# A change to a kernel

A Trainium2 kernel in Tile for eight cores. Each change is traced through the code before it is run; then its result is given, and at the end why.

## The inputs

From the reference program:

~~~python
kernel_name = 'mk_xattn_ffn_d1_seqx_r4_959b85'
~~~

The reference program's inputs, by name, type and shape, before any split over the cores:

~~~text
x: bfloat16 [4, 512, 256]
ctx_512: bfloat16 [4, 1024, 128]
L0_xattn_Wk: bfloat16 [256, 256]
L0_xattn_bk: bfloat16 [256]
L0_xattn_Wq: bfloat16 [256, 256]
L0_xattn_bq: bfloat16 [256]
L0_xattn_Wv: bfloat16 [256, 256]
L0_xattn_bv: bfloat16 [256]
L0_xattn_Wck: bfloat16 [128, 256]
L0_xattn_bck: bfloat16 [256]
L0_xattn_Wcq: bfloat16 [256, 256]
L0_xattn_bcq: bfloat16 [256]
L0_xattn_Wcv: bfloat16 [128, 256]
L0_xattn_bcv: bfloat16 [256]
L0_xattn_Wp: bfloat16 [256, 256]
L0_xattn_bp: bfloat16 [256]
L0_ffn_router_scale: bfloat16 [256]
L0_ffn_router_w: bfloat16 [256, 8]
L0_ffn_gating_w: bfloat16 [8, 2, 512, 256]
L0_ffn_linear_w: bfloat16 [8, 512, 256]
L0_ffn_per_expert_scale: bfloat16 [8]
~~~

## The kernel

This version passes the check below.

~~~python
from concourse import bass, mybir
from concourse.kernels.custom_comms.mesh import tile_mesh_allgather_device
from concourse.kernels.custom_comms.operand import get_peer_info
from concourse.libnrt import PhysicalAddress
F32 = mybir.dt.float32
BF = mybir.dt.bfloat16
HF = mybir.dt.float16
U32 = mybir.dt.uint32
AF = mybir.ActivationFunctionType
ALU = mybir.AluOpType
AX = mybir.AxisListType
GROUPS = [list(range(8))]
BIG = 65504.0
SHIFT_SELF = 2.0
SHIFT_CROSS = 6.0
def input_shard_spec():
    return {
        "x": (("core_a", "core_b"), None, None),
        "ctx_512": (("core_a", "core_b"), None, None),
        "L0_ffn_gating_w": (("core_a", "core_b", "hbm"), None, None, None),
    }
def peers_of(arm):
    chip = [PhysicalAddress(arm.pa.node_id, arm.pa.rid, pnc) for pnc in range(8)]
    pas = sorted(chip, key=lambda pa: pa.to_logical())
    rank = [pa.pnc for pa in pas].index(arm.pa.pnc)
    return rank, pas
def bc(ap, dim, n):
    if not isinstance(ap, bass.AP):
        ap = ap[:]
    ap = ap.unsqueeze(dim)
    sh = list(ap.shape)
    sh[dim] = n
    return ap.broadcast_to(sh)
def kernel(tc, ins, outs):
    nc = tc.nc
    out = outs[0]
    PE, V, S, G = nc.tensor, nc.vector, nc.scalar, nc.gpsimd
    pid = nc.partition_id()
    r = pid % 2
    L = lambda n: ins["L0_xattn_" + n]
    FW = lambda n: ins["L0_ffn_" + n]
    with (
        tc.sbuf_pool(name="c", bufs=1) as c,
        tc.sbuf_pool(name="p", bufs=4) as pp,
        tc.psum_pool(name="ps", bufs=2) as psp,
        tc.psum_pool(name="pa", bufs=2) as pap,
        tc.psum_pool(name="pm", bufs=2) as pmp,
        tc.manual_schedule(engines={mybir.EngineType.PE, mybir.EngineType.Activation}),
    ):
        def slot(dt=F32):
            return psp.tile([128, 2, 512 if dt == F32 else 1024], dt, name="s" + str(dt)[-2:], tag="s")
        def misc(dt=F32):
            return pmp.tile([128, 512 if dt == F32 else 1024], dt, name="m" + str(dt)[-2:], tag="m")
        x_sb = c.tile([128, 4, 256], BF, name="x_sb")
        xv = ins["x"][0].rearrange("(t p) d -> p t d", p=128)
        ctx_sb = c.tile([128, 8, 128], BF, name="ctx_sb")
        W = {}
        for nm in ("Wk", "Wq", "Wcq", "Wck", "Wv", "Wcv", "Wp"):
            W[nm] = c.tile([128, L(nm).shape[0] // 128, 256], BF, name=nm)
        vecs = c.tile([16, 128], BF, name="vecs")
        def ldw(eng, nm):
            eng.dma_start(out=W[nm][:], in_=L(nm).rearrange("(k p) n -> p k n", p=128))
        def ldv(eng, i, t):
            eng.dma_start(out=vecs[2 * i:2 * i + 2, :], in_=t.rearrange("(k p) -> k p", p=128))
        nc.sync.dma_start(out=x_sb[:, 0:2], in_=xv[:, 0:2])
        nc.scalar.dma_start(out=x_sb[:, 2:4], in_=xv[:, 2:4])
        ldw(nc.sync, "Wq")
        ldw(nc.scalar, "Wk")
        nc.sync.dma_start(out=ctx_sb[:], in_=ins["ctx_512"][0].rearrange("(p t) d -> p t d", p=128))
        ldv(nc.scalar, 0, L("bq"))
        ldv(nc.scalar, 1, L("bk"))
        ldv(nc.sync, 2, L("bcq"))
        ldv(nc.sync, 3, L("bck"))
        ldw(nc.sync, "Wck")
        ldw(nc.sync, "Wv")
        ldw(nc.sync, "Wcq")
        ldw(nc.sync, "Wcv")
        ldv(nc.sync, 4, FW("router_scale"))
        ldv(nc.sync, 5, L("bv"))
        ldv(nc.sync, 6, L("bcv"))
        gw = c.tile([128, 8, 256], BF, name="gw")
        nc.sync.dma_start(out=gw[:], in_=FW("gating_w")[0].rearrange("g (b p) d -> p (g b) d", p=128))
        ldw(nc.sync, "Wp")
        xo = c.tile([128, 2, 256], BF, name="xo")
        xov = ins["x"][0].rearrange("(c p two) d -> two p c d", two=2, p=128)
        nc.sync.dma_start(out=xo[:], in_=xov[bass.ds(r, 1)].squeeze(0))
        bpb = c.tile([128, 256], BF, name="bpb")
        nc.sync.dma_start(out=bpb[:], in_=bc(L("bp"), 0, 128))
        pes = c.tile([128, 8], BF, name="pes")
        nc.sync.dma_start(out=pes[:], in_=bc(FW("per_expert_scale"), 0, 128))
        rw = c.tile([128, 2, 8], BF, name="rw")
        nc.sync.dma_start(out=rw[:], in_=FW("router_w").rearrange("(k p) e -> p k e", p=128))
        lw = c.tile([128, 8, 4, 256], BF, name="lw")
        for e in range(0, 8, 2):
            nc.sync.dma_start(out=lw[:, e:e + 2], in_=FW("linear_w")[e:e + 2].rearrange("e (b p) d -> p e b d", p=128))
        half = c.tile([128, 4], F32, name="half")
        G.memset(half[:], -0.5)
        idf = c.tile([128, 128], F32, name="idf")
        G.memset(idf[:], 1.0)
        G.affine_select(out=idf[:], in_=idf[:], pattern=[[-1, 128]], compare_op=ALU.is_equal, fill=0.0, base=0,
                        channel_multiplier=1)
        identh = c.tile([128, 128], HF, name="identh")
        V.tensor_copy(out=identh[:], in_=idf[:])
        ident = c.tile([128, 128], BF, name="ident")
        V.tensor_copy(out=ident[:], in_=idf[:])
        hmask = c.tile([128, 8], F32, name="hmask")
        V.tensor_reduce(out=hmask[:], in_=idf[:].rearrange("p (h s) -> p h s", s=16), axis=AX.X, op=ALU.add)
        hmf = c.tile([128, 8, 128], HF, name="hmf")
        S.copy(out=hmf[:], in_=bc(hmask[:], 2, 128))
        msk = c.tile([128, 64], HF, name="msk")
        psA = [c.tile([128, 4, 256], HF, name=f"psA{i}") for i in range(4)]
        psB = [c.tile([128, 2, 512], HF, name=f"psB{i}") for i in range(4)]
        va = c.tile([128, 4, 16, 17], HF, name="va")
        vca = c.tile([128, 8, 16, 17], HF, name="vca")
        io8 = c.tile([128, 8], F32, name="io8")
        def late_consts():
            tri = c.tile([128, 128], F32, name="tri")
            G.memset(tri[:], BIG)
            G.affine_select(out=tri[:], in_=tri[:], pattern=[[1, 128]], compare_op=ALU.is_ge, fill=0.0, base=0,
                            channel_multiplier=-1)
            G.tensor_copy(out=msk[:], in_=tri[:, bass.ds(r, 64, step=2)])
            G.memset(va[:, :, :, 16:17], 1.0)
            for t in psA:
                G.memset(t[:, :, 0:64], 0.0)
            G.memset(vca[:, :, :, 16:17], 1.0)
            for t in psB:
                G.memset(t[:, :, 0:64], 0.0)
            G.iota(io8[:], pattern=[[1, 8]], base=0, channel_multiplier=0, allow_small_or_imprecise_dtypes=True)
        def ln_stats(src_list, nm):
            n = len(src_list)
            st = c.tile([128, n, 6], F32, name=nm + "st")
            mv = c.tile([128, n, 2], F32, name=nm + "mv")
            rs = c.tile([128, n], F32, name=nm + "rs")
            ve = c.tile([128, n], F32, name=nm + "ve")
            for t in range(n):
                V.bn_stats(out=st[:, t], in_=src_list[t])
            for t in range(n):
                V.bn_aggr(out=mv[:, t], in_=st[:, t])
            V.tensor_scalar(out=ve[:], in0=mv[:, :, 1], scalar1=1e-5, scalar2=None, op0=ALU.add)
            G.tensor_tensor(out=rs[:], in0=ve[:], in1=half[:, 0:n], op=ALU.pow)
            return mv, rs
        ln1 = [ln_stats([x_sb[:, 2 * hf + t] for t in range(2)], "l1%d" % hf) for hf in range(2)]
        late_consts()
        vps = misc(BF)
        PE.transpose(vps[:, 0:8], vecs[0:8, :], ident[0:8, 0:8])
        vec = c.tile([128, 8], F32, name="vec")
        ctxT = c.tile([128, 1024], BF, name="ctxT")
        qT = {"s": c.tile([128, 2, 256], HF, name="qTs"), "c": c.tile([128, 2, 256], HF, name="qTc")}
        qz = {"s": c.tile([128, 2, 8, 256], HF, name="qzs"), "c": c.tile([128, 2, 8, 256], HF, name="qzc")}
        kT = c.tile([128, 2, 512], HF, name="kT")
        kcT = c.tile([128, 2, 1024], HF, name="kcT")
        xn = c.tile([128, 4, 256], HF, name="xn")
        xnT = c.tile([128, 2, 512], HF, name="xnT")
        V.tensor_copy(out=vec[:], in_=vps[:, 0:8])
        def norm_half(hf):
            mv, rs = ln1[hf]
            for t in range(2):
                V.tensor_scalar(out=xn[:, 2 * hf + t], in0=x_sb[:, 2 * hf + t], scalar1=mv[:, t, 0:1],
                                scalar2=rs[:, t:t + 1], op0=ALU.subtract, op1=ALU.mult)
        def xT_half(hf):
            xps = misc(HF)
            for t in range(2):
                for kc in range(2):
                    PE.transpose(xps[:, kc * 256 + t * 128:kc * 256 + t * 128 + 128],
                                 xn[:, 2 * hf + t, kc * 128:(kc + 1) * 128], identh[:])
            V.tensor_copy(out=xnT[:, :, hf * 256:hf * 256 + 256],
                          in_=xps[:, 0:512].rearrange("p (k t) -> p k t", k=2))
        def proj_q(nm, ct, ch, meng):
            b0 = 0 if nm == "s" else 4
            qp = misc()
            for kc in range(2):
                PE.matmul(qp[:, 0:128], lhsT=W["Wq" if nm == "s" else "Wcq"][:, kc, ct * 128:(ct + 1) * 128],
                          rhs=xnT[:, kc, bass.ds(r + ch * 256, 128, step=2)], start=kc == 0, stop=kc == 1)
            V.tensor_scalar(out=qT[nm][:, ct, ch * 128:ch * 128 + 128], in0=qp[:, 0:128],
                            scalar1=vec[:, b0 + ct:b0 + ct + 1], scalar2=None, op0=ALU.add)
            meng.tensor_tensor(out=qz[nm][:, ct, :, ch * 128:ch * 128 + 128],
                               in0=bc(qT[nm][:, ct, ch * 128:ch * 128 + 128], 1, 8), in1=hmf[:], op=ALU.mult)
        def proj_k(ct, hf, eng):
            kp = misc()
            for kc in range(2):
                PE.matmul(kp[:, 0:256], lhsT=W["Wk"][:, kc, ct * 128:(ct + 1) * 128],
                          rhs=xnT[:, kc, hf * 256:hf * 256 + 256], start=kc == 0, stop=kc == 1)
            o = kT[:, ct, hf * 256:hf * 256 + 256]
            if eng is V:
                V.tensor_scalar(out=o, in0=kp[:, 0:256], scalar1=vec[:, 2 + ct:3 + ct], scalar2=None, op0=ALU.add)
            else:
                S.activation(out=o, in_=kp[:, 0:256], func=AF.Identity, bias=vec[:, 2 + ct:3 + ct])
        def proj_kc(ct, hf, eng):
            kp = misc()
            PE.matmul(kp[:], lhsT=W["Wck"][:, 0, ct * 128:(ct + 1) * 128], rhs=ctxT[:, hf * 512:(hf + 1) * 512],
                      start=True, stop=True)
            o = kcT[:, ct, hf * 512:(hf + 1) * 512]
            if eng is V:
                V.tensor_scalar(out=o, in0=kp[:], scalar1=vec[:, 6 + ct:7 + ct], scalar2=None, op0=ALU.add)
            else:
                S.activation(out=o, in_=kp[:], func=AF.Identity, bias=vec[:, 6 + ct:7 + ct])
        def proj_v(t0):
            vp = misc()
            for t in range(2):
                for kc in range(2):
                    PE.matmul(vp[:, t * 256:(t + 1) * 256], lhsT=xnT[:, kc, (t0 + t) * 128:(t0 + t + 1) * 128],
                              rhs=W["Wv"][:, kc], start=(kc == 0 and t == 0), stop=kc == 1, skip_group_check=True)
            V.tensor_copy(out=va[:, t0:t0 + 2, :, 0:16], in_=vp[:].rearrange("p (t h d) -> p t h d", t=2, d=16))
        def proj_vc(t):
            vp = misc()
            for j in range(2):
                PE.matmul(vp[:, j * 256:(j + 1) * 256], lhsT=ctxT[:, (t + j) * 128:(t + j + 1) * 128],
                          rhs=W["Wcv"][:, 0], start=j == 0, stop=True, skip_group_check=True)
            V.tensor_copy(out=vca[:, t:t + 2, :, 0:16], in_=vp[:].rearrange("p (t h d) -> p t h d", t=2, d=16))
        norm_half(0)
        xT_half(0)
        proj_q("s", 0, 0, V)
        proj_k(0, 0, S)
        cps = pap.tile([128, 1024], BF, name="cps", tag="av")
        for t in range(8):
            PE.transpose(cps[:, t * 128:(t + 1) * 128], ctx_sb[:, t], ident[:])
        S.copy(out=ctxT[:], in_=cps[:])
        proj_q("s", 1, 0, V)
        proj_k(1, 0, S)
        norm_half(1)
        def bg_front():
            proj_kc(0, 0, S)
            yield
            proj_q("c", 0, 0, V)
            yield
            proj_kc(0, 1, V)
            yield
            proj_v(0)
            yield
            proj_vc(0)
            yield
            proj_vc(2)
            yield
            proj_vc(4)
            yield
            proj_vc(6)
            yield
            xT_half(1)
            yield
            proj_q("c", 1, 0, V)
            yield
            proj_kc(1, 0, V)
            yield
            proj_kc(1, 1, V)
            yield
        def bg_late():
            for ct in range(2):
                proj_q("s", ct, 1, G)
                yield
                proj_k(ct, 1, V)
                yield
            proj_v(2)
            yield
            for ct in range(2):
                proj_q("c", ct, 1, G)
                yield
        gmine = c.tile([128, 2048], BF, name="gmine")
        gT = c.tile([128, 8, 2048], BF, name="gT")
        res = c.tile([128, 2, 256], F32, name="res")
        rws = c.tile([128, 2, 2, 8], BF, name="rws")
        def bg_w():
            for kc in range(2):
                gp = misc(BF)
                for b in range(8):
                    PE.transpose(gp[:, b * 128:b * 128 + 128], gw[:, b, kc * 128:(kc + 1) * 128], ident[:])
                V.tensor_copy(out=gmine[:, kc * 1024:(kc + 1) * 1024], in_=gp[:])
                yield
            tile_mesh_allgather_device(tc, gT[:], gmine[:], "R p f -> S p R f", replica_groups=GROUPS)
            vps = misc(BF)
            PE.transpose(vps[:, 0:16], vecs[0:16, :], ident[0:16, 0:16])
            vecb = c.tile([128, 6], BF, name="vecb")
            V.tensor_copy(out=vecb[:], in_=vps[:, 8:14])
            rwf = c.tile([128, 2, 8], F32, name="rwf")
            V.tensor_tensor(out=rwf[:], in0=rw[:], in1=bc(vecb[:, 0:2], 2, 8), op=ALU.mult)
            V.tensor_copy(out=rws[:, :, 0], in_=rwf[:])
            V.tensor_tensor(out=rws[:, :, 1], in0=rwf[:], in1=rws[:, :, 0], op=ALU.subtract)
            for ch in range(2):
                G.tensor_tensor(out=res[:, ch], in0=xo[:, ch], in1=bpb[:], op=ALU.add)
            yield
            rp = misc()
            for j in range(4):
                PE.matmul(rp[:, 0:256], lhsT=vecb[:, 2 + j:3 + j].broadcast_to([128, 128]), rhs=W["Wp"][:, j % 2],
                          start=j == 0, stop=j == 3)
            for ch in range(2):
                V.tensor_tensor(out=res[:, ch], in0=res[:, ch], in1=rp[:, 0:256], op=ALU.add)
            yield
        def score(dst, nm, kt, h, k0, q0, n):
            ct, hh = h // 8, h % 8
            PE.matmul(dst, lhsT=kt[:, ct, k0 * 128:(k0 + 1) * 128], rhs=qz[nm][:, ct, hh, q0:q0 + n], start=True,
                      stop=True, skip_group_check=True)
        class Acc:
            def __init__(self, vt):
                self.t = pap.tile([128, 16, 17], F32, name="av", tag="av")
                self.vt, self.first = vt, True
            def run(self, jobs):
                for h, P, kb in jobs:
                    PE.matmul(self.t[:, h, :], lhsT=P, rhs=self.vt[:, kb, h, :], start=self.first, stop=True,
                              skip_group_check=True)
                    self.first = False
        def do_exp(o, i, shift):
            S.activation(out=o, in_=i, func=AF.Exp, scale=0.25, bias=-shift)
        def domask(pt, n):
            dv = pt[:, :, 64:192].rearrange("p h (a b) -> p h a b", a=2)
            V.tensor_tensor(out=dv, in0=dv, in1=bc(bc(msk[:], 1, 2), 1, n), op=ALU.min)
        def unit_selfA(u):
            sl = slot()
            pt = psA[u % 4]
            hs = range(4 * u, 4 * u + 4)
            for i, h in enumerate(hs):
                o = (i % 2) * 192
                score(sl[:, i // 2, o:o + 64], "s", kT, h, 1, 64, 64)
                score(sl[:, i // 2, o + 64:o + 192], "s", kT, h, 0, 0, 128)
            do_exp(pt[:, :, 64:256].rearrange("p (a b) c -> p a b c", a=2),
                   sl[:, :, 0:384].rearrange("p a (b c) -> p a b c", b=2), SHIFT_SELF)
            domask(pt, 4)
            return [(h, pt[:, i, 128 * j:128 * j + 128], 1 - j) for i, h in enumerate(hs) for j in range(2)]
        def unit_selfB(u):
            sl = slot()
            pt = psB[u % 4]
            hs = range(2 * u, 2 * u + 2)
            for i, h in enumerate(hs):
                score(sl[:, i, 0:64], "s", kT, h, 3, 192, 64)
                score(sl[:, i, 64:192], "s", kT, h, 2, 128, 128)
                score(sl[:, i, 192:320], "s", kT, h, 0, 128, 128)
                score(sl[:, i, 320:448], "s", kT, h, 1, 128, 128)
            do_exp(pt[:, :, 64:512], sl[:, :, 0:448], SHIFT_SELF)
            domask(pt, 2)
            return [(h, pt[:, i, 128 * j:128 * j + 128], kb) for i, h in enumerate(hs)
                    for j, kb in enumerate((3, 2, 0, 1))]
        def unit_cross(ch, h):
            sl = slot()
            for k in range(8):
                score(sl[:, k // 4, (k % 4) * 128:(k % 4) * 128 + 128], "c", kcT, h, k, ch * 128, 128)
            pt = pp.tile([128, 2, 512], HF, name="pc")
            do_exp(pt[:], sl[:], SHIFT_CROSS)
            return [(h, pt[:, k // 4, (k % 4) * 128:(k % 4) * 128 + 128], k) for k in range(8)]
        def normalize(acc, nm):
            rc = c.tile([128, 16], F32, name="rc" + nm)
            y = c.tile([128, 16, 16], F32, name="y" + nm)
            V.reciprocal(out=rc[:], in_=acc.t[:, :, 16])
            V.tensor_tensor(out=y[:], in0=acc.t[:, :, 0:16], in1=bc(rc[:], 2, 16), op=ALU.mult)
            return y
        x2 = c.tile([128, 2, 256], F32, name="x2")
        fT = c.tile([128, 2, 256], HF, name="fT")
        fL = c.tile([128, 2, 256], HF, name="fL")
        xs = c.tile([128, 8, 2, 128], HF, name="xs")
        fin = c.tile([128, 2, 256], BF, name="fin")
        lnf, cws = {}, {}
        def post(ch, ys, yc):
            n = str(ch)
            Q0 = ch * 128
            y = c.tile([128, 256], F32, name="y" + n)
            V.tensor_tensor(out=y[:], in0=ys[:].rearrange("p a b -> p (a b)"),
                            in1=yc[:].rearrange("p a b -> p (a b)"), op=ALU.add)
            yield
            yT = c.tile([128, 2, 256], BF, name="yT" + n)
            yp = misc()
            for kc in range(2):
                PE.transpose(yp[:, kc * 128:(kc + 1) * 128], y[:, kc * 128:(kc + 1) * 128], idf[:])
            V.tensor_copy(out=yT[:, 0], in_=yp[:, 0:256])
            V.tensor_tensor(out=yT[:, 1], in0=yp[:, 0:256], in1=yT[:, 0], op=ALU.subtract)
            yield
            op = misc()
            for j in range(4):
                PE.matmul(op[:, 0:256], lhsT=yT[:, j // 2, (j % 2) * 128:(j % 2) * 128 + 128], rhs=W["Wp"][:, j % 2],
                          start=j == 0, stop=j == 3)
            V.tensor_tensor(out=x2[:, ch], in0=op[:, 0:256], in1=res[:, ch], op=ALU.add)
            mv, rs = ln_stats([x2[:, ch]], "l2" + n)
            xf = c.tile([128, 256], F32, name="xf" + n)
            V.tensor_scalar(out=xf[:], in0=x2[:, ch], scalar1=mv[:, 0, 0:1], scalar2=rs[:, 0:1], op0=ALU.subtract,
                            op1=ALU.mult)
            lnf[ch] = (mv, rs)
            yield
            fp = misc()
            for kc in range(2):
                PE.transpose(fp[:, kc * 128:kc * 128 + 128], xf[:, kc * 128:(kc + 1) * 128], idf[:])
            fpv = fp[:, 0:256].rearrange("p (a b) -> p a b", a=2)
            V.tensor_copy(out=fT[:, :, Q0:Q0 + 128], in_=fpv)
            V.tensor_tensor(out=fL[:, :, Q0:Q0 + 128], in0=fpv, in1=fT[:, :, Q0:Q0 + 128], op=ALU.subtract)
            yield
        def router(ch):
            n = str(ch)
            Q0 = ch * 128
            mv, rs = lnf[ch]
            lp = misc()
            for j in range(4):
                PE.matmul(lp[:, 0:16], lhsT=(fT, fL)[j // 2][:, j % 2, Q0:Q0 + 128],
                          rhs=rws[:, j % 2].rearrange("p a b -> p (a b)"), start=j == 0, stop=j == 3)
            ms = c.tile([128, 2], F32, name="ms" + n)
            V.tensor_tensor(out=ms[:, 0:1], in0=rs[:], in1=rs[:], op=ALU.mult)
            V.tensor_tensor(out=ms[:, 0:1], in0=ms[:, 0:1], in1=mv[:, :, 1], op=ALU.mult)
            V.tensor_scalar(out=ms[:, 0:1], in0=ms[:, 0:1], scalar1=1e-6, scalar2=None, op0=ALU.add)
            G.tensor_tensor(out=ms[:, 1:2], in0=ms[:, 0:1], in1=half[:, 0:1], op=ALU.pow)
            lg2 = c.tile([128, 2, 8], F32, name="lg2" + n)
            lg = c.tile([128, 8], F32, name="lg" + n)
            V.tensor_copy(out=lg2[:], in_=lp[:, 0:16].rearrange("p (b e) -> p b e", b=2))
            V.tensor_tensor(out=lg[:], in0=lg2[:, 0], in1=lg2[:, 1], op=ALU.add)
            mx = c.tile([128, 8], F32, name="mx" + n)
            mi = c.tile([128, 8], U32, name="mi" + n)
            mif = c.tile([128, 2], F32, name="mif" + n)
            V.max(out=mx[:], in_=lg[:])
            dd = c.tile([128, 1], F32, name="dd" + n)
            V.tensor_tensor(out=dd[:], in0=mx[:, 0:1], in1=mx[:, 1:2], op=ALU.subtract)
            V.tensor_tensor(out=dd[:], in0=dd[:], in1=ms[:, 1:2], op=ALU.mult)
            V.max_index(out=mi[:], in_max=mx[:], in_values=lg[:])
            V.tensor_copy(out=mif[:], in_=mi[:, 0:2])
            yield
            yield
            th = c.tile([128, 1], F32, name="th" + n)
            S.activation(out=th[:], in_=dd[:], func=AF.Tanh, scale=1.0 / 32.0)
            c2 = c.tile([128, 2], F32, name="c2" + n)
            V.tensor_scalar(out=c2[:, 0:1], in0=th[:], scalar1=0.5, scalar2=0.5, op0=ALU.mult, op1=ALU.add)
            V.tensor_scalar(out=c2[:, 1:2], in0=th[:], scalar1=-0.5, scalar2=0.5, op0=ALU.mult, op1=ALU.add)
            oh = c.tile([128, 2, 8], F32, name="oh" + n)
            for k in range(2):
                V.tensor_scalar(out=oh[:, k], in0=io8[:], scalar1=mif[:, k:k + 1], scalar2=c2[:, k:k + 1],
                                op0=ALU.is_equal, op1=ALU.mult)
            cwf = c.tile([128, 8], F32, name="cwf" + n)
            V.tensor_tensor(out=cwf[:], in0=oh[:, 0], in1=oh[:, 1], op=ALU.add)
            if ch == 1:
                cw = c.tile([128, 8], F32, name="cw" + n)
                V.tensor_tensor(out=cw[:], in0=cwf[:], in1=pes[:], op=ALU.mult)
                cws[ch] = cw
                yield
                return
            cw = c.tile([128, 8], BF, name="cw" + n)
            V.tensor_tensor(out=cw[:], in0=cwf[:], in1=pes[:], op=ALU.mult)
            yield
            yield
            for e0 in (0, 4):
                cb = misc()
                for e in range(4):
                    PE.matmul(cb[:, e * 128:e * 128 + 128], lhsT=cw[:, e0 + e:e0 + e + 1].broadcast_to([128, 128]),
                              rhs=ident[:], start=True, stop=True, skip_group_check=True)
                V.tensor_tensor(out=xs[:, e0:e0 + 4], in0=bc(fT[:, :, 0:128], 1, 4),
                                in1=bc(cb[:].rearrange("p (e t) -> p e t", e=4), 2, 2), op=ALU.mult)
                yield
        def gate(dst, e, g, hb, ch, first):
            for kc in range(2):
                w0 = kc * 1024 + g * 512 + hb * 128
                PE.matmul(dst, lhsT=gT[:, e, w0:w0 + 128],
                          rhs=xs[:, e, kc] if (g == 1 and ch == 0) else fT[:, kc, ch * 128:(ch + 1) * 128],
                          start=(kc == 0 and first), stop=kc == 1, skip_group_check=True)
        NBG = 6
        GA = c.tile([128, NBG, 2, 4, 128], BF, name="GA")
        def gates_bg(g):
            for e in range(NBG):
                for hp in range(2):
                    gb = misc()
                    for b in range(2):
                        gate(gb[:, b * 128:(b + 1) * 128], e, g, 2 * hp + b, 0, b == 0)
                    V.tensor_copy(out=GA[:, e, g, 2 * hp:2 * hp + 2],
                                  in_=gb[:, 0:256].rearrange("p (a b) -> p a b", a=2))
                    yield
        def gates_direct(e, ch):
            gp = slot()
            for g in range(2):
                for hb in range(4):
                    gate(gp[:, g, hb * 128:(hb + 1) * 128], e, g, hb, ch, hb == 0)
            ge = pp.tile([128, 512], BF, name="ge")
            S.activation(out=ge[:], in_=gp[:, 0], func=AF.Gelu_apprx_tanh)
            a2 = pp.tile([128, 4, 128], BF, name="a2")
            V.tensor_tensor(out=a2[:].rearrange("p a b -> p (a b)"), in0=gp[:, 1], in1=ge[:], op=ALU.mult)
            return a2
        def down(dst, at, e, first, last):
            for hb in range(4):
                PE.matmul(dst, lhsT=at[:, hb], rhs=lw[:, e, hb], start=(first and hb == 0), stop=(last and hb == 3),
                          skip_group_check=True)
        def run(*gens):
            for g in gens:
                yield from g
        def step():
            next(bg[0], None)
        def postA():
            for _ in post(0, ys["s0"], ys["c0"]):
                yield
                yield
            g0, rt = gates_bg(0), router(0)
            for _ in rt:
                next(g0, None)
                next(g0, None)
                yield
            for i, _ in enumerate(run(g0, gates_bg(1))):
                if i % 2:
                    yield
        units = [("s0", lambda u=u: unit_selfA(u)) for u in range(4)]
        units += [("c0", lambda h=h: unit_cross(0, h)) for h in range(16)]
        units += [("s1", lambda u=u: unit_selfB(u)) for u in range(8)]
        units += [("c1", lambda h=h: unit_cross(1, h)) for h in range(16)]
        bg = [run(bg_front(), bg_w(), bg_late())]
        n_unit = 0
        acc, cur, ys = None, None, {}
        def retire(p):
            nonlocal acc, cur
            key, js = p
            if key != cur:
                if cur is not None:
                    ys[cur] = normalize(acc, cur)
                    if cur == "c0":
                        for _ in bg[0]:
                            pass
                        bg[0] = postA()
                acc, cur = Acc(va if key[0] == "s" else vca), key
            acc.run(js)
        fifo = []
        for key, fn in units:
            fifo.append((key, fn()))
            n_unit += 1
            for _ in range(2 if n_unit <= 4 else 1):
                step()
            if len(fifo) > 2:
                retire(fifo.pop(0))
        for p in fifo:
            retire(p)
        ys["c1"] = normalize(acc, "c1")
        for _ in bg[0]:
            pass
        pB, rB = post(1, ys["s1"], ys["c1"]), router(1)
        next(pB)
        oA = pap.tile([128, 256], F32, name="oA", tag="av")
        at = c.tile([128, NBG, 4, 128], BF, name="at")
        gel = c.tile([128, NBG, 4, 128], BF, name="gel")
        for e in range(0, NBG, 2):
            S.activation(out=gel[:, e:e + 2], in_=GA[:, e:e + 2, 0], func=AF.Gelu_apprx_tanh)
        a6 = gates_direct(6, 0)
        next(pB)
        a7 = gates_direct(7, 0)
        next(pB)
        for e in range(0, NBG, 2):
            V.tensor_tensor(out=at[:, e:e + 2], in0=GA[:, e:e + 2, 1], in1=gel[:, e:e + 2], op=ALU.mult)
        for e in range(4):
            down(oA[:], at[:, e], e, e == 0, False)
        next(pB)
        down(oA[:], at[:, 4], 4, False, False)
        down(oA[:], at[:, 5], 5, False, False)
        prev = gates_direct(0, 1)
        next(rB)
        down(oA[:], a6, 6, False, False)
        down(oA[:], a7, 7, False, True)
        V.tensor_tensor(out=fin[:, 0], in0=oA[:], in1=x2[:, 0], op=ALU.add)
        accB = x2[:, 1]
        for e in range(8):
            nxt = gates_direct(e + 1, 1) if e < 7 else None
            if e == 0:
                for _ in rB:
                    pass
            ob = misc()
            down(ob[:, 0:256], prev, e, True, True)
            o = fin[:, 1] if e == 7 else c.tile([128, 256], F32, name=f"accB{e % 2}")[:]
            V.scalar_tensor_tensor(out=o, in0=ob[:, 0:256], scalar=cws[1][:, e:e + 1], in1=accB, op0=ALU.mult,
                                   op1=ALU.add)
            accB, prev = o, nxt
        recv = c.tile([128, 2, 8, 256], BF, name="recv")
        ov = out.rearrange("b (c p two) d -> c p b two d", two=2, p=128)
        with tc.collective(replica_groups=GROUPS, shared_outs=[recv[:]], sems=2) as cc:
            for arm in tc.SwitchCoreId([mybir.EngineType.Pool, mybir.EngineType.SP]):
                rank, pas = peers_of(arm)
                if rank:
                    info = get_peer_info(pas[rank], pas[0])
                    for ch in range(2):
                        cc.remote_dma(recv[:, ch, rank], fin[:, ch], remote_sem=cc.sems[ch], pid=info.peer_pid,
                                      routing_id=info.peer_routing_id, dma_engine_mask=info.peer_dma_mask)
                else:
                    cc.wait_entry_barrier(synchronizes=[recv[:]])
                    inc = sum(bin(get_peer_info(pas[q], pas[0]).peer_dma_mask).count("1") for q in range(1, 8))
                    for ch in range(2):
                        nc.sync.dma_start(out=ov[ch, :, 0, 0], in_=fin[:, ch])
                        cc.wait_inc(cc.sems[ch], inc, acquire=[recv[:]])
                        nc.sync.dma_start(out=ov[ch, :, 0, 1], in_=recv[:, ch, 1])
                        nc.sync.dma_start(out=ov[ch, :, 1:4],
                                          in_=recv[:, ch, 2:8].rearrange("p (b two) d -> p b two d", two=2))
~~~

## The check

Each version is built for the chip and then run in the instruction-level simulator with its race detector on. The run must end, and the outputs must be finite and agree with the reference within bounds. A version can fail by a data race, a semaphore race, a deadlock, NaN or inf, wrong values, a read of memory that it has not written, or a refusal by the build. The simulator fills memory that was never written with NaN and refuses most reads of bytes that still belong to an earlier tile. Tile gives a tile its slot at its first write; tiles of one tag take their slots in the order in which the code first writes them, while other ready work may be reordered; a deadlock over slots is found when the kernel is built. The race detector takes semaphore waits and drains, with what follows from them, as order. Queue order serves between TensorE's matmuls and transposes, except in the row-tile case below; on another engine it does not order a compute instruction's write after an earlier compute instruction's read, whatever the distance. It also counts as data races, when nothing orders them, two engines on one PSUM bank and 32-partition quadrant, reads included; two matmuls from different row tiles of one tiling mode into one bank and quadrant; and two Pool instructions in which different Q7 cores both read or both write the same 16 partitions, the cores being counted from each operand's start partition. A wait on an engine's compute instruction covers its earlier compute instructions. Most reads of SBUF or PSUM bytes last written under another tensor's name are refused, padding included.

## Change 1, to the kernel above

~~~diff
--- before.py
+++ after.py
@@ -76,14 +76,15 @@
         ldw(nc.sync, "Wcq")
         ldw(nc.sync, "Wcv")
         ldv(nc.sync, 4, FW("router_scale"))
-        ldv(nc.sync, 5, L("bv"))
-        ldv(nc.sync, 6, L("bcv"))
         gw = c.tile([128, 8, 256], BF, name="gw")
         nc.sync.dma_start(out=gw[:], in_=FW("gating_w")[0].rearrange("g (b p) d -> p (g b) d", p=128))
         ldw(nc.sync, "Wp")
         xo = c.tile([128, 2, 256], BF, name="xo")
         xov = ins["x"][0].rearrange("(c p two) d -> two p c d", two=2, p=128)
         nc.sync.dma_start(out=xo[:], in_=xov[bass.ds(r, 1)].squeeze(0))
+        bvb = c.tile([128, 2, 256], BF, name="bvb")
+        nc.scalar.dma_start(out=bvb[:, 0], in_=bc(L("bv"), 0, 128))
+        nc.scalar.dma_start(out=bvb[:, 1], in_=bc(L("bcv"), 0, 128))
         bpb = c.tile([128, 256], BF, name="bpb")
         nc.sync.dma_start(out=bpb[:], in_=bc(L("bp"), 0, 128))
         pes = c.tile([128, 8], BF, name="pes")
@@ -95,18 +96,23 @@
             nc.sync.dma_start(out=lw[:, e:e + 2], in_=FW("linear_w")[e:e + 2].rearrange("e (b p) d -> p e b d", p=128))
         half = c.tile([128, 4], F32, name="half")
         G.memset(half[:], -0.5)
-        idf = c.tile([128, 128], F32, name="idf")
-        G.memset(idf[:], 1.0)
-        G.affine_select(out=idf[:], in_=idf[:], pattern=[[-1, 128]], compare_op=ALU.is_equal, fill=0.0, base=0,
+        def eye(dt, nm):
+            t = c.tile([128, 128], dt, name=nm)
+            G.memset(t[:], 1.0)
+            G.affine_select(out=t[:], in_=t[:], pattern=[[-1, 128]], compare_op=ALU.is_equal, fill=0.0, base=0,
+                            channel_multiplier=1)
+            return t
+        hmask = c.tile([128, 8], HF, name="hmask")
+        G.memset(hmask[:], 1.0)
+        G.affine_select(out=hmask[:], in_=hmask[:], pattern=[[-16, 8]], compare_op=ALU.is_ge, fill=0.0, base=0,
                         channel_multiplier=1)
-        identh = c.tile([128, 128], HF, name="identh")
-        V.tensor_copy(out=identh[:], in_=idf[:])
-        ident = c.tile([128, 128], BF, name="ident")
-        V.tensor_copy(out=ident[:], in_=idf[:])
-        hmask = c.tile([128, 8], F32, name="hmask")
-        V.tensor_reduce(out=hmask[:], in_=idf[:].rearrange("p (h s) -> p h s", s=16), axis=AX.X, op=ALU.add)
+        G.affine_select(out=hmask[:], in_=hmask[:], pattern=[[16, 8]], compare_op=ALU.is_ge, fill=0.0, base=15,
+                        channel_multiplier=-1)
+        identh = eye(HF, "identh")
+        ident = eye(BF, "ident")
         hmf = c.tile([128, 8, 128], HF, name="hmf")
         S.copy(out=hmf[:], in_=bc(hmask[:], 2, 128))
+        idf = c.tile([128, 128], F32, name="idf")
         msk = c.tile([128, 64], HF, name="msk")
         psA = [c.tile([128, 4, 256], HF, name=f"psA{i}") for i in range(4)]
         psB = [c.tile([128, 2, 512], HF, name=f"psB{i}") for i in range(4)]
@@ -114,6 +120,7 @@
         vca = c.tile([128, 8, 16, 17], HF, name="vca")
         io8 = c.tile([128, 8], F32, name="io8")
         def late_consts():
+            G.tensor_copy(out=idf[:], in_=ident[:])
             tri = c.tile([128, 128], F32, name="tri")
             G.memset(tri[:], BIG)
             G.affine_select(out=tri[:], in_=tri[:], pattern=[[1, 128]], compare_op=ALU.is_ge, fill=0.0, base=0,
@@ -194,36 +201,38 @@
                 V.tensor_scalar(out=o, in0=kp[:], scalar1=vec[:, 6 + ct:7 + ct], scalar2=None, op0=ALU.add)
             else:
                 S.activation(out=o, in_=kp[:], func=AF.Identity, bias=vec[:, 6 + ct:7 + ct])
+        def ev_v(dst, vp, i):
+            V.tensor_tensor(out=dst, in0=vp[:].rearrange("p (t h d) -> p t h d", t=2, d=16),
+                            in1=bc(bvb[:, i].rearrange("p (h d) -> p h d", d=16), 1, 2), op=ALU.add)
         def proj_v(t0):
             vp = misc()
             for t in range(2):
                 for kc in range(2):
                     PE.matmul(vp[:, t * 256:(t + 1) * 256], lhsT=xnT[:, kc, (t0 + t) * 128:(t0 + t + 1) * 128],
                               rhs=W["Wv"][:, kc], start=(kc == 0 and t == 0), stop=kc == 1, skip_group_check=True)
-            V.tensor_copy(out=va[:, t0:t0 + 2, :, 0:16], in_=vp[:].rearrange("p (t h d) -> p t h d", t=2, d=16))
+            ev_v(va[:, t0:t0 + 2, :, 0:16], vp, 0)
         def proj_vc(t):
             vp = misc()
             for j in range(2):
                 PE.matmul(vp[:, j * 256:(j + 1) * 256], lhsT=ctxT[:, (t + j) * 128:(t + j + 1) * 128],
                           rhs=W["Wcv"][:, 0], start=j == 0, stop=True, skip_group_check=True)
-            V.tensor_copy(out=vca[:, t:t + 2, :, 0:16], in_=vp[:].rearrange("p (t h d) -> p t h d", t=2, d=16))
+            ev_v(vca[:, t:t + 2, :, 0:16], vp, 1)
+        cps = pap.tile([128, 1024], BF, name="cps", tag="av")
+        for t in range(8):
+            PE.transpose(cps[:, t * 128:(t + 1) * 128], ctx_sb[:, t], ident[:])
+        S.copy(out=ctxT[:], in_=cps[:])
         norm_half(0)
         xT_half(0)
         proj_q("s", 0, 0, V)
         proj_k(0, 0, S)
-        cps = pap.tile([128, 1024], BF, name="cps", tag="av")
-        for t in range(8):
-            PE.transpose(cps[:, t * 128:(t + 1) * 128], ctx_sb[:, t], ident[:])
-        S.copy(out=ctxT[:], in_=cps[:])
+        proj_kc(0, 0, S)
         proj_q("s", 1, 0, V)
         proj_k(1, 0, S)
         norm_half(1)
         def bg_front():
-            proj_kc(0, 0, S)
-            yield
             proj_q("c", 0, 0, V)
             yield
-            proj_kc(0, 1, V)
+            proj_kc(0, 1, S)
             yield
             proj_v(0)
             yield
@@ -231,11 +240,11 @@
             yield
             proj_vc(2)
             yield
+            xT_half(1)
+            yield
             proj_vc(4)
             yield
             proj_vc(6)
-            yield
-            xT_half(1)
             yield
             proj_q("c", 1, 0, V)
             yield
@@ -267,22 +276,15 @@
                 yield
             tile_mesh_allgather_device(tc, gT[:], gmine[:], "R p f -> S p R f", replica_groups=GROUPS)
             vps = misc(BF)
-            PE.transpose(vps[:, 0:16], vecs[0:16, :], ident[0:16, 0:16])
-            vecb = c.tile([128, 6], BF, name="vecb")
-            V.tensor_copy(out=vecb[:], in_=vps[:, 8:14])
+            PE.transpose(vps[:, 0:10], vecs[0:10, :], ident[0:10, 0:10])
+            vecb = c.tile([128, 2], BF, name="vecb")
+            V.tensor_copy(out=vecb[:], in_=vps[:, 8:10])
             rwf = c.tile([128, 2, 8], F32, name="rwf")
             V.tensor_tensor(out=rwf[:], in0=rw[:], in1=bc(vecb[:, 0:2], 2, 8), op=ALU.mult)
             V.tensor_copy(out=rws[:, :, 0], in_=rwf[:])
             V.tensor_tensor(out=rws[:, :, 1], in0=rwf[:], in1=rws[:, :, 0], op=ALU.subtract)
             for ch in range(2):
                 G.tensor_tensor(out=res[:, ch], in0=xo[:, ch], in1=bpb[:], op=ALU.add)
-            yield
-            rp = misc()
-            for j in range(4):
-                PE.matmul(rp[:, 0:256], lhsT=vecb[:, 2 + j:3 + j].broadcast_to([128, 128]), rhs=W["Wp"][:, j % 2],
-                          start=j == 0, stop=j == 3)
-            for ch in range(2):
-                V.tensor_tensor(out=res[:, ch], in0=res[:, ch], in1=rp[:, 0:256], op=ALU.add)
             yield
         def score(dst, nm, kt, h, k0, q0, n):
             ct, hh = h // 8, h % 8
@@ -301,7 +303,7 @@
             S.activation(out=o, in_=i, func=AF.Exp, scale=0.25, bias=-shift)
         def domask(pt, n):
             dv = pt[:, :, 64:192].rearrange("p h (a b) -> p h a b", a=2)
-            V.tensor_tensor(out=dv, in0=dv, in1=bc(bc(msk[:], 1, 2), 1, n), op=ALU.min)
+            (G if n == 4 else V).tensor_tensor(out=dv, in0=dv, in1=bc(bc(msk[:], 1, 2), 1, n), op=ALU.min)
         def unit_selfA(u):
             sl = slot()
             pt = psA[u % 4]
@@ -427,13 +429,13 @@
             V.tensor_tensor(out=cw[:], in0=cwf[:], in1=pes[:], op=ALU.mult)
             yield
             yield
-            for e0 in (0, 4):
+            for e0 in (0, 2, 4, 6):
                 cb = misc()
-                for e in range(4):
+                for e in range(2):
                     PE.matmul(cb[:, e * 128:e * 128 + 128], lhsT=cw[:, e0 + e:e0 + e + 1].broadcast_to([128, 128]),
                               rhs=ident[:], start=True, stop=True, skip_group_check=True)
-                V.tensor_tensor(out=xs[:, e0:e0 + 4], in0=bc(fT[:, :, 0:128], 1, 4),
-                                in1=bc(cb[:].rearrange("p (e t) -> p e t", e=4), 2, 2), op=ALU.mult)
+                V.tensor_tensor(out=xs[:, e0:e0 + 2], in0=bc(fT[:, :, 0:128], 1, 2),
+                                in1=bc(cb[:, 0:256].rearrange("p (e t) -> p e t", e=2), 2, 2), op=ALU.mult)
                 yield
         def gate(dst, e, g, hb, ch, first):
             for kc in range(2):
@@ -506,7 +508,7 @@
         for key, fn in units:
             fifo.append((key, fn()))
             n_unit += 1
-            for _ in range(2 if n_unit <= 4 else 1):
+            for _ in range(2 if n_unit <= 2 else 1):
                 step()
             if len(fifo) > 2:
                 retire(fifo.pop(0))
@@ -516,25 +518,26 @@
         for _ in bg[0]:
             pass
         pB, rB = post(1, ys["s1"], ys["c1"]), router(1)
-        next(pB)
+        def hot(g):
+            with tc.high_priority():
+                next(g, None)
+        hot(pB)
         oA = pap.tile([128, 256], F32, name="oA", tag="av")
         at = c.tile([128, NBG, 4, 128], BF, name="at")
         gel = c.tile([128, NBG, 4, 128], BF, name="gel")
         for e in range(0, NBG, 2):
             S.activation(out=gel[:, e:e + 2], in_=GA[:, e:e + 2, 0], func=AF.Gelu_apprx_tanh)
         a6 = gates_direct(6, 0)
-        next(pB)
+        hot(pB)
         a7 = gates_direct(7, 0)
-        next(pB)
+        hot(pB)
         for e in range(0, NBG, 2):
             V.tensor_tensor(out=at[:, e:e + 2], in0=GA[:, e:e + 2, 1], in1=gel[:, e:e + 2], op=ALU.mult)
-        for e in range(4):
+        for e in range(NBG):
             down(oA[:], at[:, e], e, e == 0, False)
-        next(pB)
-        down(oA[:], at[:, 4], 4, False, False)
-        down(oA[:], at[:, 5], 5, False, False)
+        hot(pB)
         prev = gates_direct(0, 1)
-        next(rB)
+        hot(rB)
         down(oA[:], a6, 6, False, False)
         down(oA[:], a7, 7, False, True)
         V.tensor_tensor(out=fin[:, 0], in0=oA[:], in1=x2[:, 0], op=ALU.add)
@@ -542,8 +545,8 @@
         for e in range(8):
             nxt = gates_direct(e + 1, 1) if e < 7 else None
             if e == 0:
-                for _ in rB:
-                    pass
+                for _ in range(4):
+                    hot(rB)
             ob = misc()
             down(ob[:, 0:256], prev, e, True, True)
             o = fin[:, 1] if e == 7 else c.tile([128, 256], F32, name=f"accB{e % 2}")[:]
~~~

### Trace

**Step 1. The hunks in order.**
- H1: `ldv` rows 10-13 go; a new tile `bvb` [128,2,256] BF gets two broadcast loads on the ACT queue.
- H2: `eye` builds `identh`/`ident` on Pool; `hmask` becomes HF from two selects; `idf` is only declared here.
- H3: `late_consts` fills `idf` from `ident` on Pool.
- H4: `ev_v` adds `bvb` to V; `cps` (tag `av`) moves first; `proj_kc(0,0,S)` leaves `bg_front`; `proj_kc(0,1)` moves to ACT; `xT_half(1)` moves up.
- H5: the second transpose takes 10 rows, `vecb` has 2 columns, and the `rp` block and one yield go.
- H6: `domask` runs on Pool for n == 4.
- H7: the `xs` loop makes four trips of two experts.
- H8: double steps only for two units.
- H9: `hot` wraps `pB`/`rB`; the downs for experts 0-5 come before the fourth `pB` stage; `rB` gets one call plus four.

**Step 2. Who writes each new operand?** `bvb[:, 0]` and `bvb[:, 1]` are both written whole by the two DMAs, and `ev_v` reads index 0 or 1 under that name. The source `bc(L("bv"), 0, 128)` has the form 128×256, matching the destination half. A repeated source is allowed for DMA; the destination names each element once.
The rows of `vecs` still loaded are 0-1, 2-3, 4-5, 6-7 and 8-9. The first transpose reads 0:8, the second `vecs[0:10, :]`; both lie inside. `vps[:, 8:10]` is the router scale, and `vecb[:, 0:2]` is its only remaining use. Every removed reader of columns 2-5 sat in the `rp` block, which is also gone.

**Step 3. Are the constants right?** `eye` keeps 1 where p − j == 0, which gives the identity. For `hmask` the first select keeps p − 16h ≥ 0, the second 16h + 15 − p ≥ 0. At p = 0 only h = 0 survives; at p = 37, h ≤ 2 and h ≥ 2; at p = 127, only h = 7. This equals the old reduction, and 0 and 1 are exact in HF.
`idf` is read only by the transposes in `post`, traced long after `late_consts()`. The copy BF to F32 of zeros and ones is exact. Could `ident` and `identh` share a slot, both being variable `t` in a `bufs=1` pool? They carry distinct names, and `ln_stats` keeps two `mv` tiles alive the same way under names `l10mv` and `l11mv`. So names separate them.

**Step 4. Is the V bias equivalent?** Each head output is Σ p(v + b)/Σ p = Σ pv/Σ p + b. Column 16 of `va` stays 1 and is outside `0:16`, so the denominator is untouched. Thus `ys` gains bv and `yc` gains bcv, and `post` multiplies their sum by Wp: the same term the removed `rp` added to `res`. `res` still gets `xo + bpb`.
Shapes in `ev_v`: PSUM input [128,2,16,16], bias [128,16,16] widened at dim 1 to [128,2,16,16], output the same. VectorE has one PSUM tensor input here, within the limit the Trainium skill's PSUM page states. Three free dimensions also appear in the old `xs` multiply.

**Step 5. Does each projection precede its use?** Segments of the generator: 1 qc0, 2 kc01, 3 v0, 4 vc0, 5 vc2, 6 xT1, 7 vc4, 8 vc6, 9 qc1, 10 kc10, 11 kc11, 12-13 gmine, 14 gather and `rws`, 15-18 q/k second half, 19 v2, 20-21 qc second half.
Unit 1 runs 1,2; unit 2 runs 3,4; unit 3 runs 5, then retires unit 1, which needs `va` blocks 0-1 from segment 3: present. Unit 4 runs 6. Unit 5, the first cross unit, reads `kcT` ct 0 (front call and segment 2) and `qz` c (segment 1). Unit 6 runs 8, so all of `vca` is traced before unit 7 retires unit 5. Unit 13 is head 8 and needs segments 9-11, which finish with unit 9. Units 21-28 need 15-18, finished at unit 16. Block 2-3 of `va` (19, unit 17) precedes the retirement of unit 21 at unit 23. Segments 20-21 finish at unit 19, before unit 29. No read comes ahead of its producer.

**Step 6. Front order and slots.** `cps` needs `ident` and `ctx_sb` only, and `S.copy` frees it before the accumulators take `av`. ACT then runs `ctxT`, k(0,0), kc(0,0), k(1,0) in the PE's order. Segment 2's evacuation stands on ACT after exp of unit 1, whose scores precede that matmul on PE. No cycle arises with two `m` buffers, since each tile's reader is queued behind work the PE already issued.

**Step 7. `domask` on Pool.** `psA` and `msk` are SBUF, so GpSimd's lack of a PSUM port does not matter. `dv` is [128,4,2,64], the mask broadcast to the same shape, in place on partitions 0-127, so each core keeps its own sixteen. The ACT write before and PE read after are Tile dependencies. The Trainium skill does not list which ALU ops Pool accepts for fp16 `min`; the printed code shows Pool `mult` and `pow`, not this one, so a small doubt remains.

**Step 8. `xs` and yields.** Trips e0 = 0, 2, 4, 6 cover eight experts; `cb[:, 0:256]` is fully written by two matmuls. `router(0)` now yields eight times; `postA` asks `g0` sixteen times for twelve segments, with default `None`, so exhaustion is harmless. `g0` reads `fT`, not `xs`; `gates_bg(1)`, which reads `xs`, begins after `rt` ends.

**Step 9. The tail.** `pB` has four yields and four `hot` calls; `fT` chunk 1 exists before `gates_direct(0, 1)`. `rB` has three yields; one call plus four exhausts it, so `cws[1]` is set before the first `scalar_tensor_tensor`. Could priority reorder a `misc` slot? First writes are by PE, which is under manual schedule, and same-tag first writes follow code order. The six downs read `at`, produced by VectorE from `gel` and `GA`, none of which depends on the fourth `pB` stage. `a2` uses four buffers: a6, a7, e0, e1; the fifth comes after a6's down. `tc.high_priority` itself is not printed.

**Step 10. Weighing.** No fault was found. The riskiest new access is Pool's in-place `min` on `psA`, closed on addressing by `dv` and `msk` both being SBUF over the same 128 partitions; its op legality is the residue. Forecast: the version should pass.

Verdict before the run: it passes the check (chance of passing: 85 in 100).

### Result

The version was refused by the build.

~~~text
AssertionError: tensor_tensor on nc.gpsimd: min with in0 dt.float16, in1 dt.float16 and out dt.float16 has no Pool-engine datapath: with a floating-point out the Pool engine runs only pow, or add, subtract and mult on floating-point inputs (neuron-cc: NCC_IBIR766 "the Pool engine only supports pow/add/subtract/mult for float TensorTensor", or NCC_IXCG966 / NCC_IXCG083 when in0 is a 32- or 64-bit integer); use nc.vector.tensor_tensor
~~~

## Trying a fix

The build refuses the Pool `tensor_tensor` with `min` on dt.float16 operands and output: with a floating-point output Pool runs only pow, add, subtract and mult. Step 7 left this op as an open doubt. `unit_selfA` calls `domask(pt, 4)`, so `(G if n == 4 else V)` picks Pool for `op=ALU.min`; the `psA` tile and `msk` are both HF. A repair that keeps that work on Pool must apply the causal mask with a legal op. `min` against 65504 or 0 becomes `mult` by 1 or 0, so `tri` must be filled with 1.0. `msk` serves both branches, so one op fits both. The other Pool `tensor_tensor` lines use only pow, mult and add.

~~~diff
--- before.py
+++ after.py
@@ -123,5 +123,5 @@
             G.tensor_copy(out=idf[:], in_=ident[:])
             tri = c.tile([128, 128], F32, name="tri")
-            G.memset(tri[:], BIG)
+            G.memset(tri[:], 1.0)
             G.affine_select(out=tri[:], in_=tri[:], pattern=[[1, 128]], compare_op=ALU.is_ge, fill=0.0, base=0,
                             channel_multiplier=-1)
@@ -304,5 +304,5 @@
         def domask(pt, n):
             dv = pt[:, :, 64:192].rearrange("p h (a b) -> p h a b", a=2)
-            (G if n == 4 else V).tensor_tensor(out=dv, in0=dv, in1=bc(bc(msk[:], 1, 2), 1, n), op=ALU.min)
+            (G if n == 4 else V).tensor_tensor(out=dv, in0=dv, in1=bc(bc(msk[:], 1, 2), 1, n), op=ALU.mult)
         def unit_selfA(u):
             sl = slot()
~~~

Pool accepts fp16 `mult`, as `proj_q` with `G` already uses it, and 0 and 1 are exact. On a chip the new risk is an fp16 exp that overflows: inf times 0 is NaN, where `min` gave 0. The unmasked columns from 192 on never had a clamp and passed, so overflow is unlikely. A fault hidden behind the refusal, in `high_priority` or the reordered tail, remains possible. Passing is the likelier outcome. Chance of passing: 80 in 100.

The patched version passed the check.

The run confirms that the refusal is gone and that outputs stay within bounds with the multiplied mask; it was not run on a chip. The patch cures the fault for the check and keeps `psA` masking on Pool. It gives up the clamp at 65504 in both branches: on a chip an fp16 overflow in the masked columns would now stay inf, or become NaN where the mask is 0. `BIG` is left unused.

## Why change 1 failed

The deciding rule comes from the build's message: Pool has a short list of operations for a `tensor_tensor` with a floating-point output, and the choice of engine must respect it whatever the memory and shapes. In the kernel before the change, `domask` was written as `V.tensor_tensor` for both self-attention halves, so its `ALU.min` never came under that list.

On a chip. The build refuses this version, so no program exists and nothing reaches a chip.

The trace in hindsight. Step 7 went wrong. It reached the line and raised the right question, then wrote "so a small doubt remains" and left the operation's legality open; step 10 ranked it as residue and forecast a pass.

The printed code gave a warning: the float `G.tensor_tensor` calls of the passing kernel use pow (`rs`, `ms`), mult (`qz` through `meng`) and add (`res`), while its only `min` was on `V`. So `min` on Pool had no precedent there, though the exact list of operations stands only in the message.

Step 5's count holds on a recount. Segments 15-18 run at units 13 to 16, 19 at unit 17, 20-21 at units 18 and 19; segments 9-11 run at units 7 to 9, so they finish four units before unit 13, head 8, needs them.

To carry over. When an edit moves a floating-point `tensor_tensor` from the Vector engine to Pool, check the ALU operation itself against Pool's list (pow, add, subtract, mult, by the message), not only the operands' memory and shapes.
